# A change to a kernel

A Trainium2 kernel in raw Bass. Each change is traced through the code before it is run; then its result is given, and at the end why.

## The inputs

From the reference program:

~~~python
kernel_name = 'mk_conv_preact_d2_conv_nchw128_485cb5'
~~~

The reference program's inputs, by name, type and shape:

~~~text
x: float32 [16, 128, 128, 128]
L0_conv_w_in: float32 [256, 128]
L0_conv_b_in: float32 [256]
L0_conv_kg_w1: float32 [256, 256]
L0_conv_kg_b1: float32 [256]
L0_conv_kg_w2: float32 [2304, 256]
L0_conv_kg_b2: float32 [2304]
L0_conv_w_out: float32 [128, 256]
L0_conv_b_out: float32 [128]
L1_conv_freq_mask: float32 [1, 128, 1, 1]
L1_conv_amp_w: float32 [128, 128]
L1_conv_amp_b: float32 [128]
L1_conv_phase_w: float32 [128, 128]
L1_conv_phase_b: float32 [128]
~~~

## The kernel

This version passes the check below. Parts that the changes do not touch are left out, as marked.

~~~python
import concourse.bass as bass
from concourse import mybir
from contextlib import ExitStack
F32 = mybir.dt.float32
F16 = mybir.dt.float16
ALU = mybir.AluOpType
ACT = mybir.ActivationFunctionType
B, C, H, W = 16, 128, 128, 128
HID = 2 * C
TAPS = 9
ROWS = 8
SP = ROWS * W
TP = SP // 2
STRIPS = H // ROWS
N = B * STRIPS
PW = W + 2
RING = 32
XS_SLOTS = 23
LAG1 = 19
SIDE = 56
EXTRA = 2
NB = TAPS - 1 - EXTRA
CW = W - SIDE
STATS = (B - 1) * STRIPS
GROUP = 4
EPS = 1e-5
def conv_preact_kernel(nc, x, w_in_t, b_in, w1_t, b1, w2_t, b2, w_out_t, b_out, mask, amp_w, amp_b,
                       ph_w, ph_b, cos_m, sin_m, group_m, ident_m, valid_m, out):
    ctx = ExitStack()
    with ctx:
        def sb(name, shape, dt=F32):
            return ctx.enter_context(nc.sbuf_tensor(name, shape, dt))
        def pb(name, shape):
            return ctx.enter_context(nc.psum_tensor(name, shape, F32))
        def sem(name):
            return ctx.enter_context(nc.semaphore(name))
        vectors = sb("vectors", [C, 304])
# ... lines 38 to 41 left out
        X = sb("X", [C, XS_SLOTS * SP])
        XS = sb("XS", [C, SP])
# ... lines 44 to 54 left out
        wn = sb("wn", [C, HID])
# ... lines 56 to 61 left out
        wa = sb("wa", [C, 2, 2, TAPS * C], F16)
        wtmp = sb("wtmp", [C, 3 * C])
        wb = sb("wb", [C, 2, 2, HID], F16)
# ... lines 65 to 86 left out
        st = {}
        for who in ("x", "1"):
            st[who] = {k: few(n) for k, n in
                       (("agg", 2), ("gm", 2), ("t", 1), ("v", 1), ("ln", 1), ("r0", 1), ("r", 1), ("mm", 2))}
        bnx = wm[:, 0, 0, 0:12 * STRIPS].rearrange("p (t s) -> p t s", s=6)
        w2t = X[:, STRIPS * SP:STRIPS * SP + 2 * TAPS * HID].rearrange("p (k t o) -> p k t o", k=2, t=TAPS)
        cosm, sinm, ampw, phw = (wm[:, 1, 0, i * C:(i + 1) * C] for i in range(4))
# ... lines 94 to 120 left out
        s_wa = sem("s_wa")
# ... lines 122 to 131 left out
        s_b1 = sem("s_b1")
        hk = {}
        for who in ("x", "1"):
            for k in ("agg", "mom", "gps", "gsb", "var", "ln", "r0", "r", "pool"):
                hk[who + k] = sem(f"s_{who}_{k}")
        s_wn = sem("s_wn")
        s_pps = sem("s_pps")
        s_psb = sem("s_psb")
# ... lines 140 to 149 left out
        s_ksb = sem("s_ksb")
# ... lines 151 to 157 left out
        s_wt = sem("s_wt")
        s_wsh = sem("s_wsh")
        s_wsl = sem("s_wsl")
        s_wbh = sem("s_wbh")
        s_wbl = sem("s_wbl")
        s_lps = sem("s_lps")
        s_lpt = sem("s_lpt")
        s_lb = sem("s_lb")
# ... lines 166 to 179 left out
        def half(n, t):
            return strip(n)[:, t * TP:(t + 1) * TP]
# ... lines 182 to 187 left out
        def side_out():
            return accS[:, 0:ROWS * SIDE].rearrange("p (r c) -> p r c", c=SIDE)
        def stat_strips(n):
            if n < 5:
                return (2 * n, 2 * n + 1)
            return (n + 5,) if n + 5 < STATS else ()
        def small_bank(t):
            return psA[:, t, :]
        def early_bank(n, t):
            return ((psB, psO), (psL[:], psA[:, 1, :]))[n][t]
# ... lines 198 to 250 left out
        def _(eng):
            act = nc.scalar.activation
            def moments(who, i):
                sums, squares = ((sumx, sqx) if who == "x" else
                                 (sum1[:, i % 2 * 2 * STRIPS:(i % 2 + 1) * 2 * STRIPS], sq1))
                agg = st[who]["agg"]
                eng.wait_ge(s_bx if who == "x" else s_b1, STRIPS * (i if who == "x" else i + 1))
                if i > (who == "x"):
                    eng.wait_ge(hk[who + "pool"], i)
                act(spent[:, 0:sums.shape[1]], sums[:], ACT.Copy, scale=1.0 / (H * W), accum_out=agg[:, 0:1])
                act(spent[:, 2 * STRIPS:3 * STRIPS], squares[:], ACT.Copy, scale=1.0 / (H * W),
                    accum_out=agg[:, 1:2]).then_inc(hk[who + "mom"], 1)
                eng.wait_ge(hk[who + "mom"], i + 1)
            def stats_group(who, i, ps):
                eng.wait_ge(hk[who + "gps"], i + 1)
                act(st[who]["gm"][:], ps[:, 0:2], ACT.Copy).then_inc(hk[who + "gsb"], 1)
            def stats_rstd(who, i):
                d = st[who]
                eng.wait_ge(hk[who + "var"], i + 1)
                act(d["ln"][:], d["v"][:], ACT.Ln).then_inc(hk[who + "ln"], 1)
                eng.wait_ge(hk[who + "ln"], i + 1)
                act(d["r0"][:], d["ln"][:], ACT.Exp, scale=-0.5).then_inc(hk[who + "r0"], 1)
            def pooled_out(i, ps):
                eng.wait_ge(s_pps, i + 1)
                act(pm[:], ps[:, 0:4], ACT.Copy).then_inc(s_psb, 1)
            def hidden_out(i, ps):
                eng.wait_ge(s_hps, i + 1)
                act(hcx[:, 0:1], ps[:, 0:1], ACT.Relu, bias=b1p[:, 0:1])
                act(hcx[:, 1:2], ps[:, 1:2], ACT.Relu, bias=b1p[:, 1:2]).then_inc(s_hcx, 1)
                eng.wait_ge(s_hcx, i + 1)
                act(hv[:, :, 1], hcx[:], ACT.Copy).then_inc(s_hvh, 1)
            def kernels_out(i, ps):
                eng.wait_ge(s_kps, i + 1)
                act(kraw[:], ps[:, 0:4 * TAPS], ACT.Copy).then_inc(s_ksb, 1)
            def bias_out(i, ps):
                eng.wait_ge(s_tps, i + 1)
                act(vb[:, i % 2, :], ps[0:64, 0:C], ACT.Copy).then_inc(s_vst, 1)
                act(spent[:, 0:TAPS], bk[:], ACT.Copy, accum_out=beta[:, i % 2:i % 2 + 1]).then_inc(s_beta, 1)
                eng.wait_ge(s_beta, i + 1)
            def taps_high(i, u):
                eng.wait_ge(s_wt, 3 * i + u + 1)
                act(wa[:, i % 2, 0, 3 * u * C:3 * (u + 1) * C], wtmp[:], ACT.Copy).then_inc(s_wsh, 1)
            def weights_high(i):
                eng.wait_ge(s_wn, i + 1)
                act(wb[:, i % 2, 0, :], wn[:], ACT.Copy).then_inc(s_wbh, 1)
            def layer1_bias(i, ps):
                eng.wait_ge(s_lps, i + 1)
                act(lb[:, i % 2:i % 2 + 1], ps[:, 0:1], ACT.Identity, bias=cl[:, 0:1], scale=-1.0).then_inc(s_lb, 1)
            def edge_row(ring, n, src, bias):
                s, j, pw = n % STRIPS, n % 4, ring.shape[2]
                if s == 0:
# ... lines 302 to 307 left out
            def cast(n):
                if n < STRIPS:
                    eng.wait_ge(s_first[n], 16)
                else:
                    eng.wait_ge(s_xin[n % 4], 16 * (n // 4 - 3))
                if n >= 3:
                    eng.wait_ge(s_cv, 2 * (n - 3) + 1)
                if n >= 4:
                    eng.wait_ge(s_xm, 3 * (n - 4) + 3)
                j = n % 4
                act(hi[:, 8 * j:8 * j + 8, :], rows_of(strip(n)), ACT.Copy).then_inc(s_hi, 1)
            def evacuate(n, t, bank=None):
                eng.wait_ge(s_xm, 3 * n + t + 1)
                i, j = n // STRIPS, n % 4
                if t == 0:
                    if n >= 3:
                        eng.wait_ge(s_tap, NB * (n - 2))
                    if n % STRIPS == 0:
                        eng.wait_ge(s_pl, i + 1)
                ps = rows_of(psB if bank is None else bank)
                b1 = bp[i % 2][:, 1:2]
                if (j == 0 and t == 0) or (j == 3 and t == 1):
                    edge_row(xh, n, ps[:, t * 3, :], bias=b1)
                r0 = 8 * j + 4 * t + 1
                act(xh[:, r0:r0 + 4, 1:1 + W], ps, ACT.Identity, bias=b1).then_inc(s_xe, 1)
# ... lines 333 to 341 left out
            def tap_product(n, k):
                i, j = n // STRIPS, n % 4
                eng.wait_ge(s_xe, 3 * n + 2)
                eng.wait_ge(s_kk, i + 1)
                if k == 0:
                    if n >= 1:
                        eng.wait_ge(s_tap, NB * (n - 1) + 1)
                    dst, done = tsum, s_t0
                else:
                    if k >= 2:
                        eng.wait_ge(s_ta, EXTRA * n + k - 1)
                    elif n >= 3:
                        eng.wait_ge(s_b1, n - 2)
                    dst, done = tprod, s_t1
                act(rows_of(dst[:]), xh[:, 8 * j:8 * j + 8, k:k + W], ACT.Copy,
                    scale=kk[i % 2][:, TAPS + k:TAPS + k + 1]).then_inc(done, 1)
# ... lines 358 to 391 left out
            def squares_1(n):
                s = n % STRIPS
                eng.wait_ge(s_x1, 2 * n + 2)
                eng.wait_ge(s_ta, EXTRA * min(n + 3, N))
                if n >= N - 2:
                    eng.wait_ge(s_b1, n)
                act(tprod[:], strip(n), ACT.Square, accum_out=sq1[:, s:s + 1]).then_inc(s_b1, 1)
# ... lines 399 to 410 left out
            act(m1[:, C:2 * C], small_bank(0)[:, C:2 * C], ACT.Copy, scale=maskp)
            act(nphb, phb, ACT.Copy, scale=-1.0).then_inc(s_j, 1)
            eng.wait_ge(s_i, 2)
            act(lt[:], small_bank(0)[:, 0:C], ACT.Copy, scale=1.0 / C)
            act(cl[:], small_bank(0)[:, C:C + 1], ACT.Copy, scale=1.0 / C).then_inc(s_j, 1)
            eng.wait_ge(s_j, 2)
            eng.wait_ge(s_zero, 5)
            cast(0)
            cast(1)
            stats_group("x", 0, small_bank(0))
            stats_rstd("x", 0)
            pooled_out(0, small_bank(0))
            weights_high(0)
            hidden_out(0, small_bank(0))
            for k in range(2):
                eng.wait_ge(s_w2in[k], 16)
                act(w2p[:, 0, k], w2t[:, k], ACT.Copy).then_inc(s_w2h, 1)
            kernels_out(0, small_bank(0))
            bias_out(0, small_bank(0))
            for u in range(3):
                taps_high(0, u)
            for n in range(2):
                for t in range(2):
                    evacuate(n, t, early_bank(n, t))
                evacuate_side(n, early_side(n))
            for k in range(EXTRA + 1):
                tap_product(0, k)
            def slot(n):
                b, s, m = n // STRIPS, n % STRIPS, n - LAG1
                if s == 11 and b < B - 1:
                    moments("x", b + 1)
                if n >= 1:
                    mish_side(n - 1)
                first_tap_side(n)
                if n >= 1:
                    mish_conv(n - 1, 1)
                if s == 13 and b < B - 1:
                    hidden_out(b + 1, small_bank(1))
                if s == 14 and b < B - 1:
                    bias_out(b + 1, small_bank(1))
                if n + 2 < N:
                    cast(n + 2)
                if s == 12 and b < B - 1:
                    stats_rstd("x", b + 1)
                if s == 2 and b >= 1:
                    stats_rstd("1", b - 1)
                if n >= 2:
                    squares_1(n - 2)
                if s == 1 and b >= 1:
                    moments("1", b - 1)
                if s == 13 and b < B - 1:
                    weights_high(b + 1)
                if s == 15 and b < B - 1:
                    taps_high(b + 1, 0)
                    taps_high(b + 1, 1)
                if n + 1 < N:
                    tap_product(n + 1, 0)
                    tap_product(n + 1, 1)
# ... lines 469 to 478 left out
                        tap_product(n + 1, k)
                for c in stats[0:1]:
                    squares_x(c)
                if b < B - 1:
                    if s == 11:
                        stats_group("x", b + 1, small_bank(0))
                    if s == 12:
                        pooled_out(b + 1, small_bank(0))
                    if s == 13:
                        kernels_out(b + 1, small_bank(0))
                if b >= 1:
                    if s == 1:
                        stats_group("1", b - 1, small_bank(0))
                    if s == 2:
                        layer1_bias(b - 1, small_bank(0))
                if n + 2 < N:
                    evacuate(n + 2, 1)
                mish_taps(n)
                if n + 2 < N:
                    evacuate_side(n + 2)
                if s == 15 and b < B - 1:
                    taps_high(b + 1, 2)
                if m >= 0:
                    relu(m, 1)
                for c in stats[1:2]:
# ... lines 504 to 513 left out
            squares_1(N - 1)
            moments("1", B - 1)
            stats_group("1", B - 1, small_bank(0))
            stats_rstd("1", B - 1)
            layer1_bias(B - 1, small_bank(0))
            eng.wait_ge(s_lb, B)
            for s in range(STRIPS):
                eng.wait_ge(s_lm, 2 * (N - STRIPS) + 2 * s + 2)
# ... lines 522 to 525 left out
        def _(eng):
            mm = nc.tensor.matmul
            def group_moments(who, i, ps):
                eng.wait_ge(hk[who + "mom"], i + 1)
                mm(ps[:, 0:2], groupm[:], st[who]["agg"][:], start=True, stop=True).then_inc(hk[who + "gps"], 1)
            def pooled_products(i, ps):
                eng.wait_ge(hk["xr"], i + 1)
                for h in range(2):
                    last = mm(ps[:, 2 * h:2 * h + 2], wint[:, h * C:(h + 1) * C], st["x"]["mm"][:],
                              start=True, stop=True)
                last.then_inc(s_pps, 1)
            def hidden(i, ps):
                eng.wait_ge(s_pl, i + 1)
                for h in range(2):
                    for k in range(2):
                        last = mm(ps[:, h:h + 1], w1t[:, k, h * C:(h + 1) * C], pooled[:, k:k + 1],
                                  start=(k == 0), stop=(k == 1))
                last.then_inc(s_hps, 1)
            def kernels(i, ps):
                eng.wait_ge(s_hvl, i + 1)
                for h in range(2):
                    for tap in range(TAPS):
                        o = ps[:, 2 * (h * TAPS + tap):2 * (h * TAPS + tap) + 2]
                        for k in range(2):
                            mm(o, w2p[:, 0, k, tap, h * C:(h + 1) * C], hv[:, k, 0:2], start=(k == 0), stop=False)
                            last = mm(o, w2p[:, 1, k, tap, h * C:(h + 1) * C], hv[:, k, 1:3],
                                      start=False, stop=(k == 1))
                last.then_inc(s_kps, 1)
            def bias_rows(i, ps):
                eng.wait_ge(s_bxr, i + 1)
                mm(ps[0:64, 0:C], bx[:], ident[:], start=True, stop=True).then_inc(s_tps, 1)
            def spread(i, u, ps):
                eng.wait_ge(s_kk, i + 1)
                for v in range(3):
                    tap = 3 * u + v
                    last = mm(ps[:, v * C:(v + 1) * C], kk[i % 2][:, tap:tap + 1].broadcast_to([C, C]), ident[:],
                              start=True, stop=True)
                last.then_inc(s_kbc, 1)
            def layer1_mean(i, ps):
                eng.wait_ge(hk["1r"], i + 1)
                mm(ps[:, 0:1], lt[:], st["1"]["mm"][:, 1:2], start=True, stop=True).then_inc(s_lps, 1)
            ORDER = (4, 0, 1, 2, 3, 5, 6, 7, 8)
# ... lines 568 to 655 left out
            kernels(0, small_bank(0))
            eng.wait_ge(s_ksb, 1)
            bias_rows(0, small_bank(0))
            eng.wait_ge(s_vst, 1)
            for u in range(3):
                if u > 0:
                    eng.wait_ge(s_wt, u)
                spread(0, u, small_bank(0))
            eng.wait_ge(s_valid, 1)
            def small_0(n):
                b, s = n // STRIPS, n % STRIPS
                if 13 <= s and b < B - 1:
                    eng.wait_ge(s_wa, 2 * n)
                    if s == 13:
                        hidden(b + 1, small_bank(1))
                    if s == 14:
                        bias_rows(b + 1, small_bank(1))
                    if s == 15:
                        spread(b + 1, 1, small_bank(1))
            def bank_1_free(n):
                b, s = n // STRIPS, n % STRIPS
                if n == 0:
                    eng.wait_ge(s_xe, 5)
                else:
                    eng.wait_ge(s_wa, 2 * n)
                if b < B - 1:
                    if s == 13:
                        eng.wait_ge(s_hcx, b + 2)
                    if s == 14:
                        eng.wait_ge(s_vst, b + 2)
                    if s == 15:
                        eng.wait_ge(s_wt, 3 * (b + 1) + 2)
            def small_1(n):
                b, s = n // STRIPS, n % STRIPS
                if b < B - 1 and 11 <= s:
                    eng.wait_ge(s_wa, 2 * n + 1)
                    if s == 11:
                        group_moments("x", b + 1, small_bank(0))
                    if s == 12:
                        pooled_products(b + 1, small_bank(0))
                    if s == 13:
                        kernels(b + 1, small_bank(0))
                    if s == 14:
                        spread(b + 1, 0, small_bank(0))
                    if s == 15:
                        spread(b + 1, 2, small_bank(0))
                if b >= 1 and s in (1, 2):
                    eng.wait_ge(s_wa, 2 * n + 1)
                    if s == 1:
                        group_moments("1", b - 1, small_bank(0))
                    if s == 2:
                        layer1_mean(b - 1, small_bank(0))
            def bank_0_free(n):
                b, s = n // STRIPS, n % STRIPS
                if n == 0:
                    eng.wait_ge(s_wt, 3)
                    return
                eng.wait_ge(s_wa, 2 * n - 1)
                if s == 0:
                    eng.wait_ge(s_wt, 3 * b + 3)
                if b < B - 1:
                    if s == 12:
                        eng.wait_ge(hk["xgsb"], b + 2)
                    if s == 13:
                        eng.wait_ge(s_psb, b + 2)
                    if s == 14:
                        eng.wait_ge(s_ksb, b + 2)
                    if s == 15:
                        eng.wait_ge(s_wt, 3 * (b + 1) + 1)
                if b >= 1:
                    if s == 2:
                        eng.wait_ge(hk["1gsb"], b)
                    if s == 3:
                        eng.wait_ge(s_lb, b)
            def slot(n):
                m = n - LAG1
                bank_0_free(n)
# ... lines 733 to 779 left out
        def _(eng):
            V = nc.vector
            def moments_0():
                agg = st["x"]["agg"]
                eng.wait_ge(s_b0, 2 * STRIPS)
                V.bn_aggr(agg[:], bnx).then_inc(hk["xagg"], 1)
                eng.wait_ge(hk["xagg"], 1)
                V.scalar_tensor_tensor(out=agg[:, 1:2], in0=agg[:, 0:1], scalar=agg[:, 0:1],
                                       in1=agg[:, 1:2], op0=ALU.mult, op1=ALU.add).then_inc(hk["xmom"], 1)
            def tap_matrices(i, u, ps):
                eng.wait_ge(s_wn, i + 1)
                eng.wait_ge(s_kbc, 3 * i + u + 1)
                if 3 * i + u >= 1:
                    eng.wait_ge(s_wsl, 3 * i + u)
                V.tensor_tensor(wtmp[:].rearrange("p (k o) -> p k o", o=C),
                                ps[:, 0:3 * C].rearrange("p (k o) -> p k o", o=C),
                                wn[:, None, 0:C].broadcast_to([C, 3, C]), ALU.mult).then_inc(s_wt, 1)
            def tap(n, q):
                i, j, k = n // STRIPS, n % 4, EXTRA + q
                if q == 1:
                    eng.wait_ge(s_ta, EXTRA * (n + 1))
                    if n >= 1:
                        eng.wait_ge(s_wB, n)
                else:
                    eng.wait_ge(s_tap, NB * n + q - 1)
                dy, dx = k // 3, k % 3
                if q == 1 and EXTRA < 2:
                    eng.wait_ge(s_xe, 3 * n + 2)
                if dy == 2:
                    eng.wait_ge(s_xe, min(3 * n + 4, 3 * N))
                V.scalar_tensor_tensor(out=rows_of(accB[:]), in0=xh[:, 8 * j + dy:8 * j + dy + 8, dx:dx + W],
                                       scalar=kk[i % 2][:, TAPS + k:TAPS + k + 1],
                                       in1=rows_of((tsum if q == 1 else accB)[:]),
                                       op0=ALU.mult, op1=ALU.add).then_inc(s_tap, 1)
            def side_tap(n, k):
                i, j = n // STRIPS, n % 4
                if k == 1:
                    eng.wait_ge(s_ks0, n + 1)
                else:
                    eng.wait_ge(s_st, 8 * n + k - 1)
                dy, dx = k // 3, k % 3
                V.scalar_tensor_tensor(out=side_out(), in0=side[:, 8 * j + dy:8 * j + dy + 8, dx:dx + SIDE],
                                       scalar=kk[i % 2][:, k:k + 1], in1=side_out(),
                                       op0=ALU.mult, op1=ALU.add).then_inc(s_st, 1)
            def residual(n, t):
                eng.wait_ge(s_om, 2 * n + t + 1)
                i, s = n // STRIPS, n % STRIPS
                if i >= 2 and s + t == 0:
                    eng.wait_ge(hk["1mom"], i - 1)
                k = i % 2 * 2 * STRIPS + 2 * s + t
                V.scalar_tensor_tensor(out=half(n, t), in0=psO, scalar=boutp[:, 0:1], in1=half(n, t),
                                       op0=ALU.add, op1=ALU.add, accum_out=sum1[:, k:k + 1]).then_inc(s_x1, 1)
            V.memset(xh[:], 0.0).then_inc(s_zero, 1)
            V.memset(zero, 0.0).then_inc(s_zero, 1)
# ... lines 834 to 838 left out
                    eng.wait_ge(s_first[c // 2], 16)
                V.bn_stats(bnx[:, c, :], half(c // 2, c % 2)).then_inc(s_b0, 1)
            moments_0()
            eng.wait_ge(s_const, 16 * len(consts))
            V.tensor_scalar(valid[:], valid[:], -1.0, None, ALU.add).then_inc(s_valid, 1)
            for k in range(2):
                eng.wait_ge(s_w2h, k + 1)
# ... lines 846 to 848 left out
            def slot(n):
                b, s = n // STRIPS, n % STRIPS
                build = b < B - 1
                tap(n, 1)
                if n >= 2:
                    residual(n - 2, 1)
                side_tap(n, 1)
                tap(n, 2)
                side_tap(n, 2)
                if s == 15 and build:
                    tap_matrices(b + 1, 1, small_bank(1))
                tap(n, 3)
                side_tap(n, 3)
                tap(n, 4)
                side_tap(n, 4)
                tap(n, 5)
                side_tap(n, 5)
                if s == 14 and build:
                    tap_matrices(b + 1, 0, small_bank(0))
                if s == 15 and build:
                    tap_matrices(b + 1, 2, small_bank(0))
                tap(n, 6)
                side_tap(n, 6)
                if n >= 1:
# ... lines 873 to 877 left out
            residual(N - 2, 1)
            for t in range(2):
                residual(N - 1, t)
            for s in range(STRIPS):
                m = N - STRIPS + s
                eng.wait_ge(s_fre, s + 1)
                V.tensor_tensor(strip(m), strip(m), final_z(s), ALU.add).then_inc(s_fin, 1)
        @block.gpsimd
        def _(eng):
            P = nc.gpsimd
            s_px, s_p1 = s_chain["x"], s_chain["1"]
            def variance(who, i, s):
                d = st[who]
                eng.wait_ge(hk[who + "gsb"], i + 1)
                P.tensor_tensor(d["t"][:], d["gm"][:, 0:1], d["gm"][:, 0:1], ALU.mult).then_inc(s, 1)
                eng.wait_ge(s, 7 * i + 1)
                P.tensor_tensor(d["t"][:], d["gm"][:, 1:2], d["t"][:], ALU.subtract).then_inc(s, 1)
                eng.wait_ge(s, 7 * i + 2)
                P.tensor_scalar(d["v"][:], d["t"][:], EPS, None, ALU.add).then_inc(hk[who + "var"], 1)
            def rstd(who, i, s):
                d = st[who]
                eng.wait_ge(hk[who + "r0"], i + 1)
                P.tensor_tensor(d["t"][:], d["r0"][:], d["r0"][:], ALU.mult).then_inc(s, 1)
                eng.wait_ge(s, 7 * i + 3)
                P.tensor_tensor(d["t"][:], d["t"][:], d["v"][:], ALU.mult).then_inc(s, 1)
                eng.wait_ge(s, 7 * i + 4)
                P.tensor_scalar(d["t"][:], d["t"][:], -0.5, 1.5, ALU.mult, ALU.add).then_inc(s, 1)
                eng.wait_ge(s, 7 * i + 5)
                P.tensor_tensor(d["r"][:], d["r0"][:], d["t"][:], ALU.mult).then_inc(s, 1)
                P.tensor_tensor(d["mm"][:, 0:1], d["agg"][:, 0:1], d["gm"][:, 0:1], ALU.subtract).then_inc(hk[who + "pool"], 1)
                eng.wait_ge(s, 7 * i + 6)
                eng.wait_ge(hk[who + "pool"], i + 1)
                P.tensor_tensor(d["mm"][:, 0:1], d["mm"][:, 0:1], d["r"][:], ALU.mult).then_inc(s, 1)
                P.tensor_tensor(d["mm"][:, 1:2], d["gm"][:, 0:1], d["r"][:], ALU.mult).then_inc(hk[who + "r"], 1)
                eng.wait_ge(s, 7 * i + 7)
                eng.wait_ge(hk[who + "r"], i + 1)
            def fold(i):
                if i > 0:
                    eng.wait_ge(s_wt, 3 * i)
                P.tensor_scalar(wn[:], wint[:], st["x"]["r"][:, 0:1], None, ALU.mult).then_inc(s_wn, 1)
            def pool_bias(i):
                pv = pm[:].rearrange("p (h a) -> p a h", a=2)
                eng.wait_ge(s_psb, i + 1)
                P.tensor_tensor(pooled[:], pv[:, 0, :], binp[:], ALU.add)
                P.tensor_tensor(bp[i % 2][:], binp[:], pv[:, 1, :], ALU.subtract).then_inc(s_pl, 1)
            def hidden_low(i):
                eng.wait_ge(s_hvh, i + 1)
                P.tensor_tensor(hv[:, :, 0], hcx[:], hv[:, :, 1], ALU.subtract).then_inc(s_hvl, 1)
            def kernel_bias(i):
                k2 = kk[i % 2]
                eng.wait_ge(s_ksb, i + 1)
                kv = kraw[:].rearrange("p (k a) -> p a k", a=2)
                P.tensor_tensor(k2[:], kv[:, 0, :], kv[:, 1, :], ALU.add).then_inc(s_ks, 1)
                eng.wait_ge(s_ks, i + 1)
                P.tensor_tensor(k2[:], k2[:], b2p[:], ALU.add).then_inc(s_kk, 1)
                eng.wait_ge(s_kk, i + 1)
                eng.wait_ge(s_pl, i + 1)
                P.tensor_scalar(bk[:], k2[:, 0:TAPS], bp[i % 2][:, 0:1], None, ALU.mult).then_inc(s_bst, 1)
                eng.wait_ge(s_bst, 2 * i + 1)
                P.tensor_copy(bh[:], bk[:]).then_inc(s_bst, 1)
                eng.wait_ge(s_bst, 2 * i + 2)
                P.tensor_copy(bx[:, 0:TAPS], bh[:])
                P.tensor_tensor(bx[:, 32:32 + TAPS], bk[:], bh[:], ALU.subtract).then_inc(s_bxr, 1)
            def taps_low(i, u):
                eng.wait_ge(s_wsh, 3 * i + u + 1)
                part = slice(3 * u * C, 3 * (u + 1) * C)
                P.tensor_tensor(wa[:, i % 2, 1, part], wtmp[:], wa[:, i % 2, 0, part], ALU.subtract).then_inc(s_wsl, 1)
            def weights_low(i):
                eng.wait_ge(s_wbh, i + 1)
                P.tensor_tensor(wb[:, i % 2, 1, :], wn[:], wb[:, i % 2, 0, :], ALU.subtract).then_inc(s_wbl, 1)
            def fold_1(i):
                P.tensor_scalar(lpt[:, i % 2, :], lt[:], st["1"]["r"][:, 0:1], None, ALU.mult).then_inc(s_lpt, 1)
            def cast(n):
                j = n % 4
                eng.wait_ge(s_hi, n + 1)
                P.tensor_tensor(lo[:, 8 * j:8 * j + 8, :], rows_of(strip(n)), hi[:, 8 * j:8 * j + 8, :],
                                ALU.subtract).then_inc(s_lo, 1)
            def tap_add(n, k):
                eng.wait_ge(s_t0, n + 1)
                eng.wait_ge(s_t1, EXTRA * n + k)
                if k >= 2:
                    eng.wait_ge(s_ta, EXTRA * n + k - 1)
                P.tensor_tensor(tsum[:], tsum[:], tprod[:], ALU.add).then_inc(s_ta, 1)
            def add(m, t):
                eng.wait_ge(s_re, 2 * m + t + 1)
                P.tensor_tensor(half(m, t), half(m, t), zt[:, t, :], ALU.add).then_inc(s_add, 1)
            eng.wait_ge(s_const, 16 * len(consts))
            eng.wait_ge(s_zero, 5)
# ... lines 966 to 968 left out
            rstd("x", 0, s_px)
            fold(0)
            pool_bias(0)
            weights_low(0)
            hidden_low(0)
            kernel_bias(0)
            for u in range(3):
                taps_low(0, u)
            for k in range(1, EXTRA + 1):
                tap_add(0, k)
            def slot(n):
# ... lines 980 to 982 left out
                    add(m - 1, 1)
                if n + 2 < N:
                    cast(n + 2)
                if b < B - 1:
                    if s == 12:
                        rstd("x", b + 1, s_px)
                        fold(b + 1)
                    if s == 13:
                        hidden_low(b + 1)
                        weights_low(b + 1)
                    if s == 15:
                        taps_low(b + 1, 0)
                        taps_low(b + 1, 1)
                if s == 2 and b >= 1:
                    rstd("1", b - 1, s_p1)
                    fold_1(b - 1)
                if n + 1 < N:
                    tap_add(n + 1, 1)
                if m >= 0:
                    add(m, 0)
                if n + 1 < N:
                    for k in range(2, EXTRA + 1):
                        tap_add(n + 1, k)
                if b < B - 1:
                    if s == 11:
                        variance("x", b + 1, s_px)
                    if s == 12:
                        pool_bias(b + 1)
                    if s == 13:
                        kernel_bias(b + 1)
                    if s == 15:
                        taps_low(b + 1, 2)
                if s == 1 and b >= 1:
                    variance("1", b - 1, s_p1)
            for n in range(N):
                slot(n)
            add(N - LAG1 - 1, 1)
            for m in range(N - LAG1, N - STRIPS):
# ... lines 1021 to 1068 left out
def kernel(**inputs):
# ... lines 1070 to 1074 left out
    for name, a in _layout(inputs).items():
        arrays[f"in_{name}_dram"] = a
        args[name] = nc.dram_tensor(f"in_{name}_dram", a.shape, mybir.dt.from_np(a.dtype), kind="ExternalInput").ap()
    out = nc.dram_tensor("out_0_dram", (B, C, H * W), F32, kind="ExternalOutput").ap()
# ... lines 1079 to 1082 left out
~~~

## The check

Each version is built for the chip and then run in the instruction-level simulator with its race detector on. The run must end, and the outputs must be finite and agree with the reference within bounds. A version can fail by a data race, a semaphore race, a deadlock, NaN or inf, wrong values, a read of memory that it has not written, or a refusal by the build. The simulator fills memory that was never written with NaN and refuses most reads of bytes that still belong to an earlier tile.

## Change 1, to the kernel above

~~~diff
--- before.py
+++ after.py
@@ -3,6 +3,7 @@
 from contextlib import ExitStack
 F32 = mybir.dt.float32
 F16 = mybir.dt.float16
+I32 = mybir.dt.int32
 ALU = mybir.AluOpType
 ACT = mybir.ActivationFunctionType
 B, C, H, W = 16, 128, 128, 128
@@ -24,6 +25,7 @@
 STATS = (B - 1) * STRIPS
 GROUP = 4
 EPS = 1e-5
+ROOT = 1597463007.0
 def conv_preact_kernel(nc, x, w_in_t, b_in, w1_t, b1, w2_t, b2, w_out_t, b_out, mask, amp_w, amp_b,
                        ph_w, ph_b, cos_m, sin_m, group_m, ident_m, valid_m, out):
     ctx = ExitStack()
@@ -87,7 +89,8 @@
         st = {}
         for who in ("x", "1"):
             st[who] = {k: few(n) for k, n in
-                       (("agg", 2), ("gm", 2), ("t", 1), ("v", 1), ("ln", 1), ("r0", 1), ("r", 1), ("mm", 2))}
+                       (("agg", 2), ("gm", 2), ("t", 1), ("v", 1), ("r0", 1), ("r", 1), ("mm", 2))}
+            st[who]["bits"] = sb(f"bits_{who}", [C, 1], I32)
         bnx = wm[:, 0, 0, 0:12 * STRIPS].rearrange("p (t s) -> p t s", s=6)
         w2t = X[:, STRIPS * SP:STRIPS * SP + 2 * TAPS * HID].rearrange("p (k t o) -> p k t o", k=2, t=TAPS)
         cosm, sinm, ampw, phw = (wm[:, 1, 0, i * C:(i + 1) * C] for i in range(4))
@@ -132,7 +135,7 @@
         s_b1 = sem("s_b1")
         hk = {}
         for who in ("x", "1"):
-            for k in ("agg", "mom", "gps", "gsb", "var", "ln", "r0", "r", "pool"):
+            for k in ("agg", "mom", "gps", "gsb", "var", "bit", "r0", "r", "pool"):
                 hk[who + k] = sem(f"s_{who}_{k}")
         s_wn = sem("s_wn")
         s_pps = sem("s_pps")
@@ -188,9 +191,9 @@
         def side_out():
             return accS[:, 0:ROWS * SIDE].rearrange("p (r c) -> p r c", c=SIDE)
         def stat_strips(n):
-            if n < 5:
+            if n < 6:
                 return (2 * n, 2 * n + 1)
-            return (n + 5,) if n + 5 < STATS else ()
+            return (n + 6,) if n + 6 < STATS else ()
         def small_bank(t):
             return psA[:, t, :]
         def early_bank(n, t):
@@ -264,12 +267,6 @@
             def stats_group(who, i, ps):
                 eng.wait_ge(hk[who + "gps"], i + 1)
                 act(st[who]["gm"][:], ps[:, 0:2], ACT.Copy).then_inc(hk[who + "gsb"], 1)
-            def stats_rstd(who, i):
-                d = st[who]
-                eng.wait_ge(hk[who + "var"], i + 1)
-                act(d["ln"][:], d["v"][:], ACT.Ln).then_inc(hk[who + "ln"], 1)
-                eng.wait_ge(hk[who + "ln"], i + 1)
-                act(d["r0"][:], d["ln"][:], ACT.Exp, scale=-0.5).then_inc(hk[who + "r0"], 1)
             def pooled_out(i, ps):
                 eng.wait_ge(s_pps, i + 1)
                 act(pm[:], ps[:, 0:4], ACT.Copy).then_inc(s_psb, 1)
@@ -287,12 +284,6 @@
                 act(vb[:, i % 2, :], ps[0:64, 0:C], ACT.Copy).then_inc(s_vst, 1)
                 act(spent[:, 0:TAPS], bk[:], ACT.Copy, accum_out=beta[:, i % 2:i % 2 + 1]).then_inc(s_beta, 1)
                 eng.wait_ge(s_beta, i + 1)
-            def taps_high(i, u):
-                eng.wait_ge(s_wt, 3 * i + u + 1)
-                act(wa[:, i % 2, 0, 3 * u * C:3 * (u + 1) * C], wtmp[:], ACT.Copy).then_inc(s_wsh, 1)
-            def weights_high(i):
-                eng.wait_ge(s_wn, i + 1)
-                act(wb[:, i % 2, 0, :], wn[:], ACT.Copy).then_inc(s_wbh, 1)
             def layer1_bias(i, ps):
                 eng.wait_ge(s_lps, i + 1)
                 act(lb[:, i % 2:i % 2 + 1], ps[:, 0:1], ACT.Identity, bias=cl[:, 0:1], scale=-1.0).then_inc(s_lb, 1)
@@ -418,17 +409,13 @@
             cast(0)
             cast(1)
             stats_group("x", 0, small_bank(0))
-            stats_rstd("x", 0)
             pooled_out(0, small_bank(0))
-            weights_high(0)
             hidden_out(0, small_bank(0))
             for k in range(2):
                 eng.wait_ge(s_w2in[k], 16)
                 act(w2p[:, 0, k], w2t[:, k], ACT.Copy).then_inc(s_w2h, 1)
             kernels_out(0, small_bank(0))
             bias_out(0, small_bank(0))
-            for u in range(3):
-                taps_high(0, u)
             for n in range(2):
                 for t in range(2):
                     evacuate(n, t, early_bank(n, t))
@@ -437,32 +424,26 @@
                 tap_product(0, k)
             def slot(n):
                 b, s, m = n // STRIPS, n % STRIPS, n - LAG1
-                if s == 11 and b < B - 1:
+                build = b < B - 1
+                if s == 10 and build:
                     moments("x", b + 1)
                 if n >= 1:
                     mish_side(n - 1)
                 first_tap_side(n)
                 if n >= 1:
                     mish_conv(n - 1, 1)
-                if s == 13 and b < B - 1:
-                    hidden_out(b + 1, small_bank(1))
-                if s == 14 and b < B - 1:
-                    bias_out(b + 1, small_bank(1))
+                if s == 12 and build:
+                    pooled_out(b + 1, small_bank(1))
+                if s == 13 and build:
+                    kernels_out(b + 1, small_bank(1))
+                if s == 3 and b >= 1:
+                    layer1_bias(b - 1, small_bank(1))
                 if n + 2 < N:
                     cast(n + 2)
-                if s == 12 and b < B - 1:
-                    stats_rstd("x", b + 1)
-                if s == 2 and b >= 1:
-                    stats_rstd("1", b - 1)
                 if n >= 2:
                     squares_1(n - 2)
                 if s == 1 and b >= 1:
                     moments("1", b - 1)
-                if s == 13 and b < B - 1:
-                    weights_high(b + 1)
-                if s == 15 and b < B - 1:
-                    taps_high(b + 1, 0)
-                    taps_high(b + 1, 1)
                 if n + 1 < N:
                     tap_product(n + 1, 0)
                     tap_product(n + 1, 1)
@@ -479,25 +460,19 @@
                         tap_product(n + 1, k)
                 for c in stats[0:1]:
                     squares_x(c)
-                if b < B - 1:
-                    if s == 11:
-                        stats_group("x", b + 1, small_bank(0))
-                    if s == 12:
-                        pooled_out(b + 1, small_bank(0))
-                    if s == 13:
-                        kernels_out(b + 1, small_bank(0))
-                if b >= 1:
-                    if s == 1:
-                        stats_group("1", b - 1, small_bank(0))
-                    if s == 2:
-                        layer1_bias(b - 1, small_bank(0))
+                if s == 10 and build:
+                    stats_group("x", b + 1, small_bank(0))
+                if s == 12 and build:
+                    hidden_out(b + 1, small_bank(0))
+                if s == 13 and build:
+                    bias_out(b + 1, small_bank(0))
+                if s == 1 and b >= 1:
+                    stats_group("1", b - 1, small_bank(0))
                 if n + 2 < N:
                     evacuate(n + 2, 1)
                 mish_taps(n)
                 if n + 2 < N:
                     evacuate_side(n + 2)
-                if s == 15 and b < B - 1:
-                    taps_high(b + 1, 2)
                 if m >= 0:
                     relu(m, 1)
                 for c in stats[1:2]:
@@ -514,7 +489,6 @@
             squares_1(N - 1)
             moments("1", B - 1)
             stats_group("1", B - 1, small_bank(0))
-            stats_rstd("1", B - 1)
             layer1_bias(B - 1, small_bank(0))
             eng.wait_ge(s_lb, B)
             for s in range(STRIPS):
@@ -664,14 +638,19 @@
             eng.wait_ge(s_valid, 1)
             def small_0(n):
                 b, s = n // STRIPS, n % STRIPS
-                if 13 <= s and b < B - 1:
+                if 12 <= s and b < B - 1:
                     eng.wait_ge(s_wa, 2 * n)
+                    if s == 12:
+                        pooled_products(b + 1, small_bank(1))
                     if s == 13:
-                        hidden(b + 1, small_bank(1))
+                        kernels(b + 1, small_bank(1))
                     if s == 14:
-                        bias_rows(b + 1, small_bank(1))
+                        spread(b + 1, 0, small_bank(1))
                     if s == 15:
-                        spread(b + 1, 1, small_bank(1))
+                        spread(b + 1, 2, small_bank(1))
+                if s == 3 and b >= 1:
+                    eng.wait_ge(s_wa, 2 * n)
+                    layer1_mean(b - 1, small_bank(1))
             def bank_1_free(n):
                 b, s = n // STRIPS, n % STRIPS
                 if n == 0:
@@ -679,54 +658,48 @@
                 else:
                     eng.wait_ge(s_wa, 2 * n)
                 if b < B - 1:
+                    if s == 12:
+                        eng.wait_ge(s_psb, b + 2)
+                    if s == 13:
+                        eng.wait_ge(s_ksb, b + 2)
+                    if s == 14:
+                        eng.wait_ge(s_wt, 3 * (b + 1) + 1)
+                    if s == 15:
+                        eng.wait_ge(s_wt, 3 * (b + 1) + 3)
+                if s == 3 and b >= 1:
+                    eng.wait_ge(s_lb, b)
+            def small_1(n):
+                b, s = n // STRIPS, n % STRIPS
+                if b < B - 1 and s in (10, 12, 13, 14):
+                    eng.wait_ge(s_wa, 2 * n + 1)
+                    if s == 10:
+                        group_moments("x", b + 1, small_bank(0))
+                    if s == 12:
+                        hidden(b + 1, small_bank(0))
+                    if s == 13:
+                        bias_rows(b + 1, small_bank(0))
+                    if s == 14:
+                        spread(b + 1, 1, small_bank(0))
+                if b >= 1 and s == 1:
+                    eng.wait_ge(s_wa, 2 * n + 1)
+                    group_moments("1", b - 1, small_bank(0))
+            def bank_0_free(n):
+                b, s = n // STRIPS, n % STRIPS
+                if n == 0:
+                    eng.wait_ge(s_wt, 3)
+                    return
+                eng.wait_ge(s_wa, 2 * n - 1)
+                if b < B - 1:
+                    if s == 11:
+                        eng.wait_ge(hk["xgsb"], b + 2)
                     if s == 13:
                         eng.wait_ge(s_hcx, b + 2)
                     if s == 14:
                         eng.wait_ge(s_vst, b + 2)
                     if s == 15:
                         eng.wait_ge(s_wt, 3 * (b + 1) + 2)
-            def small_1(n):
-                b, s = n // STRIPS, n % STRIPS
-                if b < B - 1 and 11 <= s:
-                    eng.wait_ge(s_wa, 2 * n + 1)
-                    if s == 11:
-                        group_moments("x", b + 1, small_bank(0))
-                    if s == 12:
-                        pooled_products(b + 1, small_bank(0))
-                    if s == 13:
-                        kernels(b + 1, small_bank(0))
-                    if s == 14:
-                        spread(b + 1, 0, small_bank(0))
-                    if s == 15:
-                        spread(b + 1, 2, small_bank(0))
-                if b >= 1 and s in (1, 2):
-                    eng.wait_ge(s_wa, 2 * n + 1)
-                    if s == 1:
-                        group_moments("1", b - 1, small_bank(0))
-                    if s == 2:
-                        layer1_mean(b - 1, small_bank(0))
-            def bank_0_free(n):
-                b, s = n // STRIPS, n % STRIPS
-                if n == 0:
-                    eng.wait_ge(s_wt, 3)
-                    return
-                eng.wait_ge(s_wa, 2 * n - 1)
-                if s == 0:
-                    eng.wait_ge(s_wt, 3 * b + 3)
-                if b < B - 1:
-                    if s == 12:
-                        eng.wait_ge(hk["xgsb"], b + 2)
-                    if s == 13:
-                        eng.wait_ge(s_psb, b + 2)
-                    if s == 14:
-                        eng.wait_ge(s_ksb, b + 2)
-                    if s == 15:
-                        eng.wait_ge(s_wt, 3 * (b + 1) + 1)
-                if b >= 1:
-                    if s == 2:
-                        eng.wait_ge(hk["1gsb"], b)
-                    if s == 3:
-                        eng.wait_ge(s_lb, b)
+                if b >= 1 and s == 2:
+                    eng.wait_ge(hk["1gsb"], b)
             def slot(n):
                 m = n - LAG1
                 bank_0_free(n)
@@ -794,6 +767,16 @@
                 V.tensor_tensor(wtmp[:].rearrange("p (k o) -> p k o", o=C),
                                 ps[:, 0:3 * C].rearrange("p (k o) -> p k o", o=C),
                                 wn[:, None, 0:C].broadcast_to([C, 3, C]), ALU.mult).then_inc(s_wt, 1)
+            def root_bits(who, i):
+                d = st[who]
+                eng.wait_ge(hk[who + "var"], i + 1)
+                V.tensor_scalar(d["bits"][:], d["v"][:].bitcast(I32), 1, None,
+                                ALU.logical_shift_right).then_inc(hk[who + "bit"], 1)
+            def root_first(who, i):
+                d = st[who]
+                eng.wait_ge(hk[who + "bit"], i + 1)
+                V.tensor_scalar(d["r0"][:].bitcast(I32), d["bits"][:], -1.0, ROOT,
+                                ALU.mult, ALU.add).then_inc(hk[who + "r0"], 1)
             def tap(n, q):
                 i, j, k = n // STRIPS, n % 4, EXTRA + q
                 if q == 1:
@@ -839,6 +822,8 @@
                     eng.wait_ge(s_first[c // 2], 16)
                 V.bn_stats(bnx[:, c, :], half(c // 2, c % 2)).then_inc(s_b0, 1)
             moments_0()
+            root_bits("x", 0)
+            root_first("x", 0)
             eng.wait_ge(s_const, 16 * len(consts))
             V.tensor_scalar(valid[:], valid[:], -1.0, None, ALU.add).then_inc(s_valid, 1)
             for k in range(2):
@@ -852,11 +837,21 @@
                 tap(n, 1)
                 if n >= 2:
                     residual(n - 2, 1)
+                if s == 11 and build:
+                    root_bits("x", b + 1)
+                if s == 2 and b >= 1:
+                    root_bits("1", b - 1)
                 side_tap(n, 1)
+                if s == 11 and build:
+                    root_first("x", b + 1)
+                if s == 2 and b >= 1:
+                    root_first("1", b - 1)
                 tap(n, 2)
                 side_tap(n, 2)
+                if s == 14 and build:
+                    tap_matrices(b + 1, 0, small_bank(1))
                 if s == 15 and build:
-                    tap_matrices(b + 1, 1, small_bank(1))
+                    tap_matrices(b + 1, 2, small_bank(1))
                 tap(n, 3)
                 side_tap(n, 3)
                 tap(n, 4)
@@ -864,9 +859,7 @@
                 tap(n, 5)
                 side_tap(n, 5)
                 if s == 14 and build:
-                    tap_matrices(b + 1, 0, small_bank(0))
-                if s == 15 and build:
-                    tap_matrices(b + 1, 2, small_bank(0))
+                    tap_matrices(b + 1, 1, small_bank(0))
                 tap(n, 6)
                 side_tap(n, 6)
                 if n >= 1:
@@ -878,6 +871,8 @@
             residual(N - 2, 1)
             for t in range(2):
                 residual(N - 1, t)
+            root_bits("1", B - 1)
+            root_first("1", B - 1)
             for s in range(STRIPS):
                 m = N - STRIPS + s
                 eng.wait_ge(s_fre, s + 1)
@@ -890,30 +885,38 @@
                 d = st[who]
                 eng.wait_ge(hk[who + "gsb"], i + 1)
                 P.tensor_tensor(d["t"][:], d["gm"][:, 0:1], d["gm"][:, 0:1], ALU.mult).then_inc(s, 1)
-                eng.wait_ge(s, 7 * i + 1)
+                eng.wait_ge(s, 15 * i + 1)
                 P.tensor_tensor(d["t"][:], d["gm"][:, 1:2], d["t"][:], ALU.subtract).then_inc(s, 1)
-                eng.wait_ge(s, 7 * i + 2)
+                eng.wait_ge(s, 15 * i + 2)
                 P.tensor_scalar(d["v"][:], d["t"][:], EPS, None, ALU.add).then_inc(hk[who + "var"], 1)
             def rstd(who, i, s):
                 d = st[who]
+                k = 15 * i + 2
                 eng.wait_ge(hk[who + "r0"], i + 1)
-                P.tensor_tensor(d["t"][:], d["r0"][:], d["r0"][:], ALU.mult).then_inc(s, 1)
-                eng.wait_ge(s, 7 * i + 3)
-                P.tensor_tensor(d["t"][:], d["t"][:], d["v"][:], ALU.mult).then_inc(s, 1)
-                eng.wait_ge(s, 7 * i + 4)
-                P.tensor_scalar(d["t"][:], d["t"][:], -0.5, 1.5, ALU.mult, ALU.add).then_inc(s, 1)
-                eng.wait_ge(s, 7 * i + 5)
-                P.tensor_tensor(d["r"][:], d["r0"][:], d["t"][:], ALU.mult).then_inc(s, 1)
+                for step in range(3):
+                    src = d["r0"] if step == 0 else d["r"]
+                    P.tensor_tensor(d["t"][:], src[:], src[:], ALU.mult).then_inc(s, 1)
+                    eng.wait_ge(s, k + 1)
+                    P.tensor_tensor(d["t"][:], d["t"][:], d["v"][:], ALU.mult).then_inc(s, 1)
+                    eng.wait_ge(s, k + 2)
+                    P.tensor_scalar(d["t"][:], d["t"][:], -0.5, 1.5, ALU.mult, ALU.add).then_inc(s, 1)
+                    eng.wait_ge(s, k + 3)
+                    if step < 2:
+                        P.tensor_tensor(d["r"][:], src[:], d["t"][:], ALU.mult).then_inc(s, 1)
+                        k += 4
+                        eng.wait_ge(s, k)
+                P.tensor_tensor(d["r"][:], d["r"][:], d["t"][:], ALU.mult).then_inc(s, 1)
                 P.tensor_tensor(d["mm"][:, 0:1], d["agg"][:, 0:1], d["gm"][:, 0:1], ALU.subtract).then_inc(hk[who + "pool"], 1)
-                eng.wait_ge(s, 7 * i + 6)
+                eng.wait_ge(s, 15 * i + 14)
                 eng.wait_ge(hk[who + "pool"], i + 1)
                 P.tensor_tensor(d["mm"][:, 0:1], d["mm"][:, 0:1], d["r"][:], ALU.mult).then_inc(s, 1)
                 P.tensor_tensor(d["mm"][:, 1:2], d["gm"][:, 0:1], d["r"][:], ALU.mult).then_inc(hk[who + "r"], 1)
-                eng.wait_ge(s, 7 * i + 7)
+                eng.wait_ge(s, 15 * i + 15)
                 eng.wait_ge(hk[who + "r"], i + 1)
             def fold(i):
                 if i > 0:
                     eng.wait_ge(s_wt, 3 * i)
+                    eng.wait_ge(s_wbl, i)
                 P.tensor_scalar(wn[:], wint[:], st["x"]["r"][:, 0:1], None, ALU.mult).then_inc(s_wn, 1)
             def pool_bias(i):
                 pv = pm[:].rearrange("p (h a) -> p a h", a=2)
@@ -938,11 +941,15 @@
                 eng.wait_ge(s_bst, 2 * i + 2)
                 P.tensor_copy(bx[:, 0:TAPS], bh[:])
                 P.tensor_tensor(bx[:, 32:32 + TAPS], bk[:], bh[:], ALU.subtract).then_inc(s_bxr, 1)
-            def taps_low(i, u):
-                eng.wait_ge(s_wsh, 3 * i + u + 1)
-                part = slice(3 * u * C, 3 * (u + 1) * C)
+            def taps_halves(i, u):
+                k, part = 3 * i + u + 1, slice(3 * u * C, 3 * (u + 1) * C)
+                eng.wait_ge(s_wt, k)
+                P.tensor_copy(wa[:, i % 2, 0, part], wtmp[:]).then_inc(s_wsh, 1)
+                eng.wait_ge(s_wsh, k)
                 P.tensor_tensor(wa[:, i % 2, 1, part], wtmp[:], wa[:, i % 2, 0, part], ALU.subtract).then_inc(s_wsl, 1)
-            def weights_low(i):
+            def weights_halves(i):
+                eng.wait_ge(s_wn, i + 1)
+                P.tensor_copy(wb[:, i % 2, 0, :], wn[:]).then_inc(s_wbh, 1)
                 eng.wait_ge(s_wbh, i + 1)
                 P.tensor_tensor(wb[:, i % 2, 1, :], wn[:], wb[:, i % 2, 0, :], ALU.subtract).then_inc(s_wbl, 1)
             def fold_1(i):
@@ -969,11 +976,11 @@
             rstd("x", 0, s_px)
             fold(0)
             pool_bias(0)
-            weights_low(0)
+            weights_halves(0)
             hidden_low(0)
             kernel_bias(0)
             for u in range(3):
-                taps_low(0, u)
+                taps_halves(0, u)
             for k in range(1, EXTRA + 1):
                 tap_add(0, k)
             def slot(n):
@@ -983,19 +990,13 @@
                     add(m - 1, 1)
                 if n + 2 < N:
                     cast(n + 2)
-                if b < B - 1:
-                    if s == 12:
-                        rstd("x", b + 1, s_px)
-                        fold(b + 1)
-                    if s == 13:
-                        hidden_low(b + 1)
-                        weights_low(b + 1)
-                    if s == 15:
-                        taps_low(b + 1, 0)
-                        taps_low(b + 1, 1)
-                if s == 2 and b >= 1:
-                    rstd("1", b - 1, s_p1)
-                    fold_1(b - 1)
+                build = b < B - 1
+                if s == 12 and build:
+                    pool_bias(b + 1)
+                if s == 13 and build:
+                    kernel_bias(b + 1)
+                if s in (14, 15) and build:
+                    taps_halves(b + 1, 0 if s == 14 else 2)
                 if n + 1 < N:
                     tap_add(n + 1, 1)
                 if m >= 0:
@@ -1003,17 +1004,21 @@
                 if n + 1 < N:
                     for k in range(2, EXTRA + 1):
                         tap_add(n + 1, k)
-                if b < B - 1:
-                    if s == 11:
-                        variance("x", b + 1, s_px)
-                    if s == 12:
-                        pool_bias(b + 1)
-                    if s == 13:
-                        kernel_bias(b + 1)
-                    if s == 15:
-                        taps_low(b + 1, 2)
+                if s == 10 and build:
+                    variance("x", b + 1, s_px)
+                if s == 11 and build:
+                    rstd("x", b + 1, s_px)
+                    fold(b + 1)
+                if s == 12 and build:
+                    hidden_low(b + 1)
+                    weights_halves(b + 1)
+                if s == 14 and build:
+                    taps_halves(b + 1, 1)
                 if s == 1 and b >= 1:
                     variance("1", b - 1, s_p1)
+                if s == 2 and b >= 1:
+                    rstd("1", b - 1, s_p1)
+                    fold_1(b - 1)
             for n in range(N):
                 slot(n)
             add(N - LAG1 - 1, 1)
~~~

### Trace

**Step 1, hunks in order.**
- `I32` and `ROOT` are added. In `st`, `ln` goes and `bits` comes, a `[C, 1]` int32 SBUF tensor per chain. Semaphore `ln` becomes `bit`.
- `stat_strips`: the threshold moves from 5 to 6, the offset from 5 to 6.
- ScalarE loses `stats_rstd`, `taps_high`, `weights_high`. Small evacuations move: moments and group to s=10; pooled (bank 1) and hidden (bank 0) to 12; kernels (bank 1) and bias (bank 0) to 13; layer1 bias to 3 (bank 1).
- TensorE: `small_0`, `small_1`, `bank_0_free`, `bank_1_free` are rewritten to match.
- VectorE gains `root_bits`, `root_first`; `tap_matrices` u=0, 1, 2 go to slot 14 bank 1, slot 14 bank 0, slot 15 bank 1.
- GpSimd: 15 chain counts per batch, three Newton steps, `taps_halves`, `weights_halves`, a `s_wbl` wait in `fold`, new slots.

**Step 2, stat strips.** n=0..5 gives strips 0..11, n=6 gives 12, n=9 gives 15, n=10 gives 16, n=233 gives 239 = STATS-1. `moments("x", 1)` at slot 10 waits `s_bx` >= 16, so the sixteen strips 0..15 are issued by slot 9. Strip 16 follows in slot 10 after `moments` on ScalarE, the relation that slot 11 had before. `sum_x` and `load_stat` are left out.

**Step 3, chain counts.** `variance` increments twice. `rstd` has k=15i+2: step 0 waits 15i+3, +4, +5, writes `r`, then waits 15i+6. Step 1 waits +7, +8, +9, then +10. Step 2 waits +11, +12, +13. The final `r` makes 15i+14, the `mm` product 15i+15. For i=0 the total is 15, and the next `variance` waits 16. Each `t` write follows a wait covering the previous `t` read. The counts agree.

**Step 4, root arithmetic.** Is the integer work legal? `logical_shift_right` with int32 in and out runs on VectorE; the Trainium skill, on DVE scalar operands, says logical shifts are exact on the 32-bit lane. `root_first` computes in fp32, so about 10^9 is rounded by up to about 64 bit-units, near 2^-17 relative. The guess is already about 3.4% off; three Newton steps take it to roughly 1.8e-3, 5e-6, then fp32 rounding. `v` is positive by EPS. Values stay sound.

**Step 5, hazards on v, bits, r0.** `root_bits` waits `var`; `root_first` waits `bit`; GpSimd waits `r0`. Could `variance` of the next batch overwrite `v` early? GpSimd has already passed `r0`, after `bit`, after the read of `v`. Could `r0` be rewritten while GpSimd reads? The next `var` follows `eng.wait_ge(s, 15 * i + 15)`. `bits` has VectorE as its only writer, before its only reader.

**Step 6, prologue.** VectorE now blocks on `var` before `valid` and the `w2h` waits. `var` needs GpSimd's variance (in left-out lines), ScalarE's `stats_group`, TensorE's `group_moments`, and `moments_0`, which precedes. The printed ScalarE lines before `stats_group` need `s_i`, `s_j`, `s_zero` and casts. `s_valid` is awaited by TensorE only after `spread(0, 2)`. No cycle is visible. GpSimd's `taps_halves(0, u)` releases `s_wsl` before VectorE's u+1, which feeds `s_wt` to TensorE.

**Step 7, batch 1 schedule at b=0.** Slot 10: moments, group into bank 0, `stats_group`, `variance` at GpSimd's end. Slot 11: VectorE root, then GpSimd `rstd` and `fold`. `bank_0_free(11)` waits `xgsb` >= 2. Slot 12: `pooled_products` needs `xr` >= 2 from slot 11; ScalarE's `pooled_out` follows `mish_conv(n-1, 1)`; `bank_1_free(12)` waits `s_psb` >= 2. `pool_bias` then gives `s_pl` 2, `hidden` fills bank 0, `hidden_out` drains it, and `bank_0_free(13)` waits `s_hcx` >= 2. `hidden_low` and then `weights_halves` end GpSimd's slot.

**Step 8, slots 13 to 15.** `kernels` (bank 1) needs `s_hvl` 2; `kernels_out` gives `s_ksb` 2; `kernel_bias` gives `s_kk` and `s_bxr`; `bias_rows` uses bank 0 and `bank_0_free(14)` waits `s_vst` 2. Does GpSimd stall ScalarE in a ring? `tap_product(n+1, 2)` needs `tap_add(n+1, 1)`, placed after `kernel_bias`, which needs only `s_ksb`, issued earlier on ScalarE. No ring.
Slot 14: u=0 in bank 1 gives `s_wt` 4 (for `bank_1_free(14)`), GpSimd gives `s_wsl` 4, u=1 in bank 0 gives `s_wt` 5, awaited by `bank_0_free(15)`. Slot 15: u=2 in bank 1 waits `s_wsl` 5, posted at the end of GpSimd's slot 14; `bank_1_free(15)` waits `s_wt` 6. VectorE reaches u=2 without `tap_add(n+1)`, since `tap(n, 1)` needs `s_ta` 2(n+1) from the slot before. The removed slot 0 wait on `3 * b + 3` guarded u=2 in bank 0, which is no longer there.

**Step 9, moved writers.** Would GpSimd overwrite `wn` early? `fold` waits `s_wt` 3i (VectorE readers) and `s_wbl` i (its own reads). `wtmp` is rewritten after `s_wsl`, which follows both new reads. The half of `wb` written in slot 12 was used for batch b-1; GpSimd's `cast(n + 2)` waits `s_hi`, and ScalarE's cast waits `s_xm` for strip n-2, already in batch b. The half of `wa` is written after `s_wt` from slot 14's spread, past batch b-1's convolutions on TensorE. `bp`, `kk`, `vb` and `beta` alternate by batch.

**Step 10, chain "1".** Slot 1 group, bank 0, freed at slot 2 by `1gsb` >= b. Slot 2 root and `rstd`, then `fold_1`. Slot 3 `layer1_mean` in bank 1, freed by `s_lb` >= b. With LAG1=19, batch b-1's first `relu` falls in slot 3 as well. `layer1_bias` is issued earlier in that ScalarE slot, but its completion before `relu` reads `lb` rests on `relu`'s waits or the place of `layer1`; both are left out, so this stays open. At the tail VectorE's root for B-1 follows all residuals, and ScalarE's moments do not depend on it.

**Step 11, build.** Two one-column tensors add a few bytes; the semaphore count is unchanged. The fp16 copies on GpSimd touch only SBUF.

**Step 12, weighing.** No printed line gives a failure. The riskiest new access is `lb` in slot 3, with hidden closing lines; next is bank 1 at slot 15, closed by `eng.wait_ge(s_wt, 3 * (b + 1) + 3)`. The forecast is a pass, with residual risk of a data race.

Verdict before the run: it passes the check (chance of passing: 77 in 100).

### Result

The version passed the check. It also gave the right result on a Trainium2 chip.

## Why change 1 passed

A near version failed with a data race:

~~~text
RaceCondition: Single-core race (core 0)
READ(vectors) without proper synchronization with prior op WRITE(vectors) which is Pool instruction #79, but this READ is only synchronized with Pool instructions through #77.
Prior Instruction I-51471 :  PL TensorTensor wait:S[s_x_gsb]>=2 out=[dt.float32@vectors_set+286:[[304, 128], [1, 1]]] in=[dt.float32@vectors_set+284:[[304, 128], [1, 1]], dt.float32@vectors_set+284:[[304, 128], [1, 1]]] op=AluOpType.mult  update:S[s_chain_x]++1
[cut]
~~~

From that version to this one:

~~~diff
--- before.py
+++ after.py
@@ -886,11 +886,11 @@
                 eng.wait_ge(hk[who + "gsb"], i + 1)
                 P.tensor_tensor(d["t"][:], d["gm"][:, 0:1], d["gm"][:, 0:1], ALU.mult).then_inc(s, 1)
-                eng.wait_ge(s, 14 * i + 1)
+                eng.wait_ge(s, 15 * i + 1)
                 P.tensor_tensor(d["t"][:], d["gm"][:, 1:2], d["t"][:], ALU.subtract).then_inc(s, 1)
-                eng.wait_ge(s, 14 * i + 2)
+                eng.wait_ge(s, 15 * i + 2)
                 P.tensor_scalar(d["v"][:], d["t"][:], EPS, None, ALU.add).then_inc(hk[who + "var"], 1)
             def rstd(who, i, s):
                 d = st[who]
-                k = 14 * i + 2
+                k = 15 * i + 2
                 eng.wait_ge(hk[who + "r0"], i + 1)
                 for step in range(3):
@@ -908,9 +908,9 @@
                 P.tensor_tensor(d["r"][:], d["r"][:], d["t"][:], ALU.mult).then_inc(s, 1)
                 P.tensor_tensor(d["mm"][:, 0:1], d["agg"][:, 0:1], d["gm"][:, 0:1], ALU.subtract).then_inc(hk[who + "pool"], 1)
-                eng.wait_ge(s, 14 * i + 13)
+                eng.wait_ge(s, 15 * i + 14)
                 eng.wait_ge(hk[who + "pool"], i + 1)
                 P.tensor_tensor(d["mm"][:, 0:1], d["mm"][:, 0:1], d["r"][:], ALU.mult).then_inc(s, 1)
                 P.tensor_tensor(d["mm"][:, 1:2], d["gm"][:, 0:1], d["r"][:], ALU.mult).then_inc(hk[who + "r"], 1)
-                eng.wait_ge(s, 14 * i + 14)
+                eng.wait_ge(s, 15 * i + 15)
                 eng.wait_ge(hk[who + "r"], i + 1)
             def fold(i):
~~~

The easiest place to break was the count on `s`, the chain semaphore that `variance` and `rstd` share. One batch now posts two increments in `variance`, four in each of the first two steps (three on `t`, one on `r`), three in the last step, one for the final `r` and one for the `mm` product: 2 + 4 + 4 + 3 + 1 + 1 = 15. The waits use exactly that stride: `eng.wait_ge(s, 15 * i + 1)`, `k = 15 * i + 2`, `15 * i + 14`, `15 * i + 15`.

The near version used stride 14. After batch 0 the semaphore stands at 15, so for i=1 `eng.wait_ge(s, 14 * i + 1)` asks for 15 and is met before the new `t` product has finished. The next instruction, which reads `d["t"]`, then has no order with it. The message fits: the prior write is a Pool `mult` waiting `S[s_x_gsb]>=2` (i=1) that updates `s_chain_x`. The reader is cut from the message; it is likely the following `subtract`. In this version the wait is 16, which only that product can supply.

The rule, that a wait on the chain semaphore must count every increment up to the one it is to cover, comes from the code; the message confirms that program order on Pool does not replace it.

The trace in hindsight. The forecast was right. Step 3 decided it: it recounts to 15 per batch, with step waits 15i+3 to 15i+13, then 15i+14 and 15i+15, and i=1 first waiting 16.

Step 4 gives rough figures, and they hold: from a guess 3.4% off, e' = 1.5e² gives 1.7e-3, 4.5e-6 and about 3e-11, which is below fp32 rounding.

Steps 2, 6 and 10 rested partly on left-out lines (`sum_x`, the early GpSimd lines, `relu`, `layer1`). The result settles for this run the open doubt in step 10 about `lb` in slot 3 and the deadlock question in step 6.

To carry over. When a chain of same-engine operations on GpSimd gains steps under one running semaphore, recount every increment per round and compare it with the stride in each wait, testing the second round, since the first passes with a wrong stride.
